# A change to a kernel

A Trainium2 kernel in raw Bass for eight cores. Each change is traced through the code before it is run; then its result is given, and at the end why.

## The inputs

From the reference program:

~~~python
kernel_name = 'mk_dlrm_tower_d1_rec_r8_9814b5'
~~~

The reference program's inputs, by name, type and shape, before any split over the cores:

~~~text
dense_ctx: float32 [2048, 16]
ids: int32 [2048, 40]
tbl_0: float32 [12500, 32]
tbl_1: float32 [1250, 32]
tbl_2: float32 [1000, 32]
tbl_3: float32 [12500, 32]
tbl_4: float32 [125000, 32]
tbl_5: float32 [125000, 32]
tbl_6: float32 [1000, 32]
tbl_7: float32 [125000, 32]
tbl_8: float32 [1250, 32]
tbl_9: float32 [1000, 32]
tbl_10: float32 [12500, 32]
tbl_11: float32 [1250, 32]
tbl_12: float32 [125000, 32]
tbl_13: float32 [12500, 32]
tbl_14: float32 [1250, 32]
tbl_15: float32 [1000, 32]
tbl_16: float32 [12500, 32]
tbl_17: float32 [12500, 32]
tbl_18: float32 [125000, 32]
tbl_19: float32 [12500, 32]
tbl_20: float32 [125000, 32]
tbl_21: float32 [1000, 32]
tbl_22: float32 [1000, 32]
tbl_23: float32 [1000, 32]
tbl_24: float32 [12500, 32]
tbl_25: float32 [12500, 32]
tbl_26: float32 [12500, 32]
tbl_27: float32 [1250, 32]
tbl_28: float32 [1000, 32]
tbl_29: float32 [1000, 32]
tbl_30: float32 [1000, 32]
tbl_31: float32 [12500, 32]
tbl_32: float32 [1000, 32]
tbl_33: float32 [1250, 32]
tbl_34: float32 [12500, 32]
tbl_35: float32 [1000, 32]
tbl_36: float32 [1000, 32]
tbl_37: float32 [1250, 32]
tbl_38: float32 [1000, 32]
tbl_39: float32 [12500, 32]
W_top1: float32 [796, 512]
b_top1: float32 [512]
W_top2: float32 [512, 256]
b_top2: float32 [256]
W_top3: float32 [256, 1]
L0_rec_W: float32 [780, 32, 32]
~~~

## The kernel

This version passes the check below. Lines that stand in the diff are not repeated here, as marked.

~~~python
import math
from contextlib import ExitStack
import numpy as np
import concourse.bass as bass
from concourse import mybir
from concourse.alu_op_type import AluOpType as ALU
F32 = mybir.dt.float32
I32 = mybir.dt.int32
ACT = mybir.ActivationFunctionType
CORES = 8
P = 128
FIELDS = 40
DIM = 32
PER = P // DIM
GROUPS = FIELDS // PER
BATCH = 2048
ROWS = BATCH // CORES
BT = ROWS // P
# ... lines 19 to 25 stand in the diff
SMALL = (2, 6, 9, 15, 21, 22, 23, 28, 29, 30, 32, 35, 36, 38, 1, 8, 11, 14, 27, 33)[:PER * HOT_GROUPS]
SMALL_ROWS = (1000,) * 14 + (1250,) * 6
HOT = len(SMALL)
GROUP_ROWS = [max(SMALL_ROWS[PER * g:PER * (g + 1)]) for g in range(HOT_GROUPS)]
CHUNKS = [-(-rows // P) for rows in GROUP_ROWS]
CHUNK_AT = [sum(CHUNKS[:g]) for g in range(HOT_GROUPS + 1)]
CHUNK_OF = [(g, c) for g in range(HOT_GROUPS) for c in range(CHUNKS[g])]
CHUNK_COLS = PER * DIM
TABLE_AT = [CHUNK_COLS * at for at in CHUNK_AT]
COLD = tuple(f for f in range(FIELDS) if f not in SMALL)
ORDER = [0] * FIELDS
for _i, _n in enumerate(HOT_AT):
    ORDER[PER * _n:PER * (_n + 1)] = SMALL[PER * _i:PER * (_i + 1)]
for _i, _n in enumerate(COLD_AT):
    ORDER[PER * _n:PER * (_n + 1)] = COLD[PER * _i:PER * (_i + 1)]
DIAGONAL = (((0, (1, 2)), (1, (3,))), ((2, (1, 3)), (3, (0,))))
TILES = 4
def all_units():
    halves = [(n, h) for n in range(GROUPS) for h in range(n)]
    at = [[] for _ in range(GROUPS)]
    waiting, diagonals = [], []
    for n in range(GROUPS):
        waiting += [(m, h) for m, h in halves if m == n]
        while len(waiting) > 1:
            two = sorted((waiting.pop(0), waiting.pop(0)), key=lambda x: x[1])
            at[n] += [("quad", two, 0), ("quad", two, 1)]
        if n % 2:
            diagonals.append(("diagonal", n - 1))
        if len(diagonals) == 2:
            at[n] += diagonals
            diagonals = []
    at[GROUPS - 1] += diagonals + [("half", half) for half in waiting]
    return at
# ... lines 59 to 74 stand in the diff
    if _u[0] == "quad":
        FIRST_COL.append(_cols if _u[2] == 0 else FIRST_COL[-1])
        _cols += 2 * P if _u[2] == 1 else 0
    else:
# ... lines 79 to 85 stand in the diff
    unit, out = UNIT_LIST[u], []
    for j in range(TILES):
        i, k = divmod(j, 2)
        if unit[0] == "quad":
            n, h = unit[1][k]
            q = 2 * unit[2] + i
            out.append((FIRST_COL[u] + P * k, [(q, PER * n + q, h, range(PER))]))
        elif unit[0] == "half":
            n, h = unit[1]
            out.append((FIRST_COL[u] + P * j, [(j, PER * n + j, h, range(PER))]))
        else:
            n = unit[1] + k
            out.append((FIRST_COL[u] + P * j, [(q, PER * n + q, n, places) for q, places in DIAGONAL[i]]))
    return out
def last_group(u):
    unit = UNIT_LIST[u]
# ... lines 102 to 131 stand in the diff
        self.slots = []
        self.free = [0.0] * T_RING
        self.pe, self.dve, self.act = START, 0.0, 0.0
# ... lines 135 to 170 stand in the diff
        self.product_at.append(self.dve)
        return self.dve
    def copied(self, length):
        self.act = max(self.act, self.pe + MATMUL_TO_OTHER) + length
        return self.act
    def could_start(self):
        out = []
# ... lines 178 to 217 stand in the diff
        return first
    def take(self, start, step):
# ... lines 220 to 296 stand in the diff
            return ctx.enter_context(nc.sbuf_tensor(name, shape, dt))
        def ps(name, shape):
# ... lines 299 to 305 stand in the diff
        table = sb("table", [P, TABLE_AT[-1]])
        gathered = sb("gathered", [P, len(COLD_AT), BT, P])
        emb = sb("emb", [P, GROUPS, ROWS])
        w_sb = sb("w_sb", [P, W_COLS])
        prod = sb("prod", [P, PROD_RING, TILES, ROWS])
# ... lines 311 to 317 stand in the diff
        h2 = sb("h2", [P, M2, ROWS])
        y = sb("y_sb", [1, ROWS])
        blank = sb("blank", [P, ROWS])
        blank2 = sb("blank2", [P, 1])
# ... lines 322 to 334 stand in the diff
        table_loaded = [sem(f"table_loaded{g}") for g in range(HOT_GROUPS)]
        dense_loaded = sem("dense_loaded")
        w_loaded = [sem(f"w_loaded{p}") for p in range(PIECES)]
        w1_loaded = sem("w1_loaded")
        w2_loaded = sem("w2_loaded")
# ... lines 340 to 346 stand in the diff
        drained = sem("drained")
# ... lines 348 to 357 stand in the diff
        a2_ready = sem("a2_ready")
        y_ready = sem("y_ready")
        y_copied = sem("y_copied")
        y_stored = sem("y_stored")
# ... lines 362 to 385 stand in the diff
            for i, n in enumerate(COLD_AT):
                for q in range(PER):
                    k = PER * n + q
                    for t in range(BT):
                        pace = GATHER_PACE[BT * (PER * i + q) + t]
                        if pace and pace != GATHER_PACE[BT * (PER * i + q) + t - 1]:
                            pool.wait_ge(p_ready, pace)
                        nc.gpsimd.indirect_dma_start(
                            gathered[:, i, t, DIM * q:DIM * (q + 1)], None, tables[ORDER[k]],
                            bass.IndirectOffsetOnAxis(ap=idx[:, t, k:k + 1], axis=0),
                        ).then_inc(gather_done[i], 16)
                        before = BT * (PER * i + q) + t
                        if before:
                            pool.wait_ge(paused, before)
                        nc.gpsimd.memset(pause[:, :], 0.0).then_inc(paused, 1)
        @block.tensor
# ... lines 402 to 417 stand in the diff
                slot_free(s)
# ... lines 419 to 436 stand in the diff
                q, f = fields[0][:2]
                rows = slice(DIM * q, DIM * (q + 1))
                if UNIT_LIST[u][0] != "quad":
                    rows = slice(P // 2 * (q // 2), P // 2 * (q // 2 + 1))
                return nc.tensor.matmul(t_ps[:, s % T_RING, j, :], w_sb[rows, col:col + P], emb[rows, f // PER, :],
                                        start=True, stop=True)
            def unit_ready(u):
                if u in FIRST_OF_PIECE:
                    pe.wait_ge(w_loaded[PIECE_OF[u]], 16)
                if u in FIRST_OF_GROUP:
                    pe.wait_ge(emb_ready, last_group(u) + 1)
            def fill_two(s, u):
                unit_ready(u)
                unit_ready(u + 1)
                if s[0] >= T_RING and not {SLOTS[i - T_RING][0] for i in s} <= {"unit"}:
                    slot_free(s[0])
                slot_free(s[1])
                if UNIT_LIST[u][0] == "quad":
                    tile(s[0], u, 0)
                    tile(s[0], u, 2)
                    tile(s[1], u + 1, 0)
                    tile(s[1], u + 1, 2)
                    tile(s[0], u, 1)
                    tile(s[0], u, 3).then_inc(t_ready, 1)
                    tile(s[1], u + 1, 1)
                    tile(s[1], u + 1, 3).then_inc(t_ready, 1)
                else:
                    for i in range(2):
                        tile(s[i], u + i, 0)
                        tile(s[i], u + i, 2)
# ... lines 467 to 522 stand in the diff
                        if k == M1 - 1:
                            last.then_inc(h2_ready, 1)
                for k in range(M2):
                    pe.wait_ge(a2_ready, k + 1)
# ... lines 527 to 532 stand in the diff
                elif step == "look_up":
# ... lines 534 to 569 stand in the diff
                    done = nc.scalar.activation(h2[:, m, :], t_ps[:, s2 % T_RING, 2 * m, :], ACT.Relu,
                                                bias=b2_sb[:, m:m + 1])
                    done._wait_ge(h2_ready, m + 1)
                    done.then_inc(a2_ready, 1)
                done = nc.scalar.copy(y[0:1, :], t_ps[0:1, s3 % T_RING, 0, :])
                done._wait_ge(y_ready, 1)
                done.then_inc(y_copied, 1)
                act.wait_ge(y_copied, 1)
# ... lines 578 to 591 stand in the diff
        @block.vector
        def _(dve):
# ... lines 594 to 606 stand in the diff
                                 (prod[:, u % PROD_RING, :, :], t_ps[:, s % T_RING, :, :]))
                if unit[0] == "quad":
                    h, g = (x[1] for x in unit[1])
                    second = emb[:, h:g + 1:max(g - h, 1), :].unsqueeze(1)
                elif unit[0] == "half":
                    second = emb[:, unit[1][1]:unit[1][1] + 1, :].unsqueeze(1)
                else:
                    second = emb[:, unit[1]:unit[1] + 2, :].unsqueeze(1)
# ... lines 615 to 639 stand in the diff
def pair_number(i, j):
    return i * FIELDS - i * (i + 1) // 2 + (j - i - 1)
def pair_of(first, second):
    return pair_number(min(first, second), max(first, second)), first > second
def build(shapes):
    nc = bass.Bass("TRN2", target_bir_lowering=False)
    aps = {k: nc.dram_tensor(k, shape, mybir.dt.from_np(dtype), kind="ExternalInput").ap()
           for k, (shape, dtype) in shapes.items()}
    out = nc.dram_tensor("y", (1, ROWS), F32, kind="ExternalOutput").ap()
    tower(nc, aps["ids"], aps["hot_ids"], aps["consts"], aps["hot_tables"], aps["dense_w"],
          {f: aps[f"tbl_{f}"] for f in COLD}, aps["weights"], aps["w1"], aps["w2"], out)
    return nc
def kernel(**inputs):
    from concourse.bass_utils import run_bass_kernel_spmd
    a = {k: np.asarray(v) for k, v in inputs.items()}
    pairs = a["L0_rec_W"]
    turned = pairs.transpose(0, 2, 1)
    weights = np.zeros((PER, DIM, W_COLS // DIM, DIM), np.float32)
    w1 = np.zeros((P, ZBLOCKS, H1), np.float32)
    for u in range(UNITS):
        for j, (col, fields) in enumerate(tile_pairs(u)):
            block, row = z_place(u, j)
            for q, field, h, places in fields:
                for p in places:
                    k, is_turned = pair_of(ORDER[field], ORDER[PER * h + p])
                    weights[q, :, col // DIM + p, :] = turned[k] if is_turned else pairs[k]
                    w1[row + p, block] = a["W_top1"][k]
    consts = np.zeros((P, CONSTS), np.float32)
    consts[np.arange(P), IDENT + np.arange(P)] = 1.0
# ... lines 669 to 675 stand in the diff
    hot_tables = np.zeros((P, TABLE_AT[-1]), np.float32)
    for i, f in enumerate(SMALL):
        g, q = divmod(i, PER)
        rows = np.zeros((CHUNKS[g] * P, DIM), np.float32)
        rows[:SMALL_ROWS[i]] = a[f"tbl_{f}"]
        for c in range(CHUNKS[g]):
            col = TABLE_AT[g] + CHUNK_COLS * c + DIM * q
            hot_tables[:, col:col + DIM] = rows[P * c:P * (c + 1)]
    shared = {
        "weights": weights.reshape(P, W_COLS),
        "w1": w1,
        "consts": consts,
        "hot_tables": hot_tables,
        "w2": np.ascontiguousarray(a["W_top2"].reshape(M1, P, H2).transpose(1, 0, 2)),
# ... lines 690 to 696 stand in the diff
    dense_w = [np.concatenate([dense_t[c], a["W_top1"][-DENSE:]], axis=1) for c in range(CORES)]
    maps = [{**shared, "ids": np.ascontiguousarray(ids[c]), "hot_ids": np.ascontiguousarray(hot_ids[c]),
             "dense_w": np.ascontiguousarray(dense_w[c])}
            for c in range(CORES)]
    nc = build({k: (v.shape, v.dtype) for k, v in maps[0].items()})
    r = run_bass_kernel_spmd(nc, maps, core_ids=list(range(CORES)))
    return np.concatenate([r.results[c]["y"].reshape(ROWS, 1) for c in range(CORES)])
~~~

## The check

Each version is built for the chip and then run in the instruction-level simulator with its race detector on. The run must end, and the outputs must be finite and agree with the reference within bounds. A version can fail by a data race, a semaphore race, a deadlock, NaN or inf, wrong values, a read of memory that it has not written, or a refusal by the build. The simulator fills memory that was never written with NaN and refuses most reads of bytes that still belong to an earlier tile.

## Change 1, to the kernel above

~~~diff
--- before.py
+++ after.py
@@ -19,7 +19,7 @@
 DENSE = 16
 H1, H2 = 512, 256
 M1, M2 = H1 // P, H2 // P
-KIND = "HHHGHGGHGG"
+KIND = "HHHGHGGGGG"
 HOT_AT = [n for n in range(GROUPS) if KIND[n] == "H"]
 COLD_AT = [n for n in range(GROUPS) if KIND[n] == "G"]
 HOT_GROUPS = len(HOT_AT)
@@ -59,16 +59,12 @@
 UNITS_AT = all_units()
 UNIT_LIST = [u for us in UNITS_AT for u in us]
 UNITS = len(UNIT_LIST)
-TWO_BLOCKS = 2 * P // (TILES * PER)
-LAST = UNITS // TWO_BLOCKS * TWO_BLOCKS
-ZBLOCKS = 2 * (UNITS // TWO_BLOCKS) + 1
-SELS = P // (4 * PER)
-assert UNITS - LAST == 2
+SELS = P // (TILES * PER)
+BLOCK_STARTS = [*range(0, UNITS, SELS)]
+BLOCK_ENDS = [*BLOCK_STARTS[1:], UNITS]
+ZBLOCKS = len(BLOCK_STARTS)
 def z_place(u, j):
-    if u >= LAST:
-        return ZBLOCKS - 1, DIM * j + PER * (u - LAST)
-    r = u % TWO_BLOCKS
-    return 2 * (u // TWO_BLOCKS) + j % 2, DIM * (2 * (r % 2) + j // 2) + PER * (r // 2)
+    return u // SELS, DIM * j + PER * (u % SELS)
 FIRST_COL = []
 _cols = 0
 for _u in UNIT_LIST:
@@ -79,7 +75,8 @@
         FIRST_COL.append(_cols)
         _cols += TILES * P
 W_COLS = _cols
-PIECES = 3
+PIECE_GROUPS = (3, 6, 7, 9)
+PIECES = len(PIECE_GROUPS)
 def end_col(u):
     return FIRST_COL[u] + (2 if UNIT_LIST[u][0] == "quad" else TILES) * P
 def tile_pairs(u):
@@ -102,30 +99,46 @@
     if unit[0] == "quad":
         return max(n for n, _ in unit[1])
     return unit[1][0] if unit[0] == "half" else unit[1] + 1
-PIECE_ENDS = []
-for _p in range(PIECES):
-    _want = W_COLS * (_p + 1) // PIECES
-    PIECE_ENDS.append(min((end_col(u) for u in range(UNITS) if end_col(u) >= _want), default=W_COLS))
-PIECE_ENDS[-1] = W_COLS
+PIECE_ENDS = [max(end_col(u) for u in range(UNITS) if last_group(u) <= n) for n in PIECE_GROUPS]
 PIECE_OF = [min(p for p in range(PIECES) if PIECE_ENDS[p] >= end_col(u)) for u in range(UNITS)]
 T_RING = 3
 PROD_RING = 6
 HOT_RING = 8
-WARM = 7
+WARM = 8
 PAUSE = 240
-EARLY, LATE = (0, 1), (2, 3)
-MIDDLE = 4
-HOT_IDS_AT = (12, 18, 26, 33, 80)
-TABLES_AT = (17, 23, 31, 39, 86)
-WEIGHTS_AT = (52, 70, 98)
-LAYER1_AT = 105
-GATHER_AT, GATHER_EVERY = 24, 4.3
-GATHER_BEHIND = 18
+QUARTERS = (0, 2, 1, 3)
+Z_BANK, TURN_BANK = 0, 1
+IDS_BYTES, TABLE_BYTES, CONST_BYTES = 4 * P * PER * ROWS, 4 * P * P, 4 * P * 400
+FIRST_LOAD, BYTES_EACH = 9.3, 115e3
+GATHER_BEHIND = 17
+GATHER_FIRST, GATHER_EACH, GATHER_LANDS = 15, 3.45, 10
 START = 15
 FILL, FILL_HALVES, DRAIN, TURN, MATMUL, CHANGE = 2.5, 4.6, 2.35, 1.5, 1.0, 0.45
 MATMUL_TO_OTHER, TO_MATMUL = 0.3, 0.45
-LAYER1_ROOM = 1.0
-ONE_HOT, PRODUCT, COPY, COPY2 = 1.7, 2.75, 1.1, 1.6
+LAYER1_ROOM, LAYER1_CHANGE = 0.6, 0.2
+FILL_DELAY = 0.6
+LENGTHS = {"look_up": 0.0, "turn": TURN, "drain_units": DRAIN}
+ONE_HOT, ONE_HOT_ACT, PRODUCT, COPY = 1.95, 4.8, 2.75, 1.1
+def load_order():
+    loads = [("first", 0, 4 * P * FIRST)]
+    for g in range(HOT_GROUPS):
+        if g == 3:
+            loads.append(("weights", 0, 4 * P * PIECE_ENDS[0]))
+        loads.append(("hot_ids", g, IDS_BYTES))
+        loads.append(("table", g, TABLE_BYTES * CHUNKS[g]))
+        if g == 0:
+            loads.append(("consts", 0, CONST_BYTES))
+    loads += [("weights", 1, 4 * P * (PIECE_ENDS[1] - PIECE_ENDS[0])), ("dense", 0, 4 * DENSE * (ROWS + H1)),
+              ("weights", 2, 4 * P * (PIECE_ENDS[2] - PIECE_ENDS[1])), ("w1", 0, 4 * P * ZBLOCKS * H1),
+              ("weights", 3, 4 * P * (PIECE_ENDS[3] - PIECE_ENDS[2])), ("w2", 0, 4 * P * M1 * H2)]
+    return loads
+FIRST = BT * FIELDS + max(CHUNKS) + 1
+LOADS = load_order()
+LANDS = {}
+_bytes = 0
+for _what, _i, _n in LOADS:
+    _bytes += _n
+    LANDS[_what, _i] = FIRST_LOAD + _bytes / BYTES_EACH
 class Plan:
     def __init__(self):
         self.order = [("warm",)]
@@ -135,36 +148,48 @@
         self.emb = []
         self.one_hots = []
         self.looked_up = []
+        self.gathers = []
         self.unit = 0
         self.undrained = []
         self.product_at = []
         self.z_at = {}
         self.z_free = 0.0
-        self.middle_out = None
-        layer1 = [("middle", k, m) for k in ("dense", *range(MIDDLE)) for m in LATE]
-        layer1 += [("early", k, m) for k in ("dense", *range(ZBLOCKS - 1)) for m in EARLY]
-        layer1 += [("late", k, m) for k in ("middle", *range(MIDDLE, ZBLOCKS - 1)) for m in LATE]
-        layer1 += [(kind, ZBLOCKS - 1, m) for kind, ms in (("early", EARLY), ("late", LATE)) for m in ms]
-        self.layer1 = layer1
+        self.turn_free = 0.0
+        self.layer1 = {m: ["dense", *range(ZBLOCKS)] for m in QUARTERS}
     def slot(self, *what):
         self.slots.append(what)
         return len(self.slots) - 1
     def slot_at(self, ahead=0):
         return max(self.free[(len(self.slots) + i) % T_RING] for i in range(ahead + 1))
+    def next_one_hot(self):
+        ready = LANDS["hot_ids", CHUNK_OF[len(self.one_hots)][0]]
+        k = len(self.one_hots) - HOT_RING
+        if k >= 0:
+            if k >= len(self.looked_up):
+                return None
+            ready = max(ready, self.looked_up[k])
+        return min((max(self.dve, ready) + ONE_HOT, "dve"), (max(self.act, ready) + ONE_HOT_ACT, "act"))
     def one_hots_before(self, time, want=math.inf):
         while len(self.one_hots) < min(CHUNK_AT[-1], want):
-            k = len(self.one_hots)
-            g, c = CHUNK_OF[k]
-            start = max(self.dve, HOT_IDS_AT[g])
-            if k >= HOT_RING:
-                if k - HOT_RING >= len(self.looked_up):
-                    return
-                start = max(start, self.looked_up[k - HOT_RING])
-            if start + ONE_HOT > time:
+            made = self.next_one_hot()
+            if made is None or made[0] > time:
                 return
-            self.dve = start + ONE_HOT
-            self.one_hots.append(self.dve)
-            self.order.append(("one_hot", g, c))
+            if made[1] == "dve":
+                self.dve = made[0]
+            else:
+                self.act = made[0]
+            self.order.append(("one_hot", made[1], *CHUNK_OF[len(self.one_hots)]))
+            self.one_hots.append(made)
+    def gathered_at(self, i):
+        for j in range(len(self.gathers), BT * PER * (i + 1)):
+            time = self.gathers[-1] + GATHER_EACH if j else GATHER_FIRST
+            pace = gather_pace(j)
+            if pace > len(self.product_at):
+                return math.inf
+            if pace:
+                time = max(time, self.product_at[pace - 1] + MATMUL_TO_OTHER)
+            self.gathers.append(time)
+        return self.gathers[BT * PER * (i + 1) - 1] + GATHER_LANDS
     def product(self, s):
         self.dve = max(self.dve, self.pe + MATMUL_TO_OTHER) + PRODUCT
         self.free[s % T_RING] = self.dve
@@ -178,40 +203,47 @@
         n = len(self.emb)
         if n < GROUPS and KIND[n] == "H":
             g = HOT_AT.index(n)
-            made = len(self.one_hots)
-            rest = max(self.dve, HOT_IDS_AT[g]) + ONE_HOT * (CHUNK_AT[g + 1] - made)
-            ready = [self.one_hots[k] if k < made else rest for k in range(CHUNK_AT[g], CHUNK_AT[g + 1])]
-            out.append((max(self.slot_at(), TABLES_AT[g], ready[-1] - len(ready) + 1), 1, ("look_up", n, g)))
+            ends = [x[0] for x in self.one_hots[CHUNK_AT[g]:CHUNK_AT[g + 1]]]
+            rest = CHUNK_AT[g + 1] - max(CHUNK_AT[g], len(self.one_hots))
+            if rest:
+                each = ONE_HOT * ONE_HOT_ACT / (ONE_HOT + ONE_HOT_ACT)
+                ends.append(max(min(self.dve, self.act), LANDS["hot_ids", g]) + ONE_HOT + each * (rest - 1))
+            ready = max(ends) - MATMUL * CHUNKS[g] + 1
+            out.append((max(self.slot_at(), LANDS["table", g], ready), 1, ("look_up", n, g)))
         elif n < GROUPS:
-            i = COLD_AT.index(n)
-            out.append((max(self.slot_at(), GATHER_AT + GATHER_EVERY * BT * PER * (i + 1)), 1, ("turn", n)))
+            out.append((max(self.turn_free, self.gathered_at(COLD_AT.index(n))), 1, ("turn", n)))
         u = self.unit
-        if u < UNITS and max(last_group(u), last_group(u + 1)) < n and len(self.undrained) < 2:
+        if u < UNITS and max(last_group(u), last_group(u + 1)) < n and len(self.undrained) < PROD_RING // 2:
             out.append((max(self.slot_at(1), self.emb[last_group(u)], self.emb[last_group(u + 1)],
-                            WEIGHTS_AT[PIECE_OF[u + 1]]), 0, ("fill_two", u)))
+                            LANDS["weights", PIECE_OF[u + 1]]), 0, ("fill_two", u)))
         if self.undrained:
             u, ready = self.undrained[0]
-            out.append((ready if u % TWO_BLOCKS else max(ready, self.z_free), 2, ("drain_units", u)))
-        ready = self.layer1_ready(u)
-        if ready is not None:
-            out.append((ready, 3, ("layer1",)))
+            out.append((max(ready, self.z_free), 2, ("drain_units", u)))
+        out.append((self.next_layer1()[0], 3, ("layer1",)))
         return [(max(self.pe, ready + TO_MATMUL), rank, step) for ready, rank, step in out if ready < math.inf]
-    def layer1_ready(self, u):
-        if not self.layer1:
-            return None
-        kind, k, m = self.layer1[0]
-        if kind == "early" and k == "dense":
-            return max(LAYER1_AT, self.middle_out)
+    def next_layer1(self):
+        return min(((self.piece_ready(ks[0], m), i, m) for i, (m, ks) in enumerate(self.layer1.items()) if ks),
+                   default=(math.inf, 0, 0))
+    def piece_ready(self, k, m):
         if k == "dense":
-            return LAYER1_AT
-        if k == "middle":
-            return self.slot_at() if u == UNITS else None
-        return self.z_at.get(k)
+            ready = max(LANDS["w1", 0], LANDS["dense", 0])
+        else:
+            ready = max(self.z_at.get(k, math.inf), LANDS["w1", 0])
+        if m == 3:
+            if self.unit < UNITS:
+                return math.inf
+            return ready if ("late",) in self.slots else max(ready, self.slot_at())
+        if m == 2 and len(self.emb) < GROUPS:
+            return math.inf
+        return max(ready, self.z_free if m == 1 else self.turn_free)
     def choose(self):
         steps = self.could_start()
         if not steps:
             return None
         first = min(steps, key=lambda x: (round(2 * x[0]), x[1]))
+        fill = next((x for x in steps if x[1] == 0), None)
+        if fill and first[1] in (1, 2) and first[0] + LENGTHS[first[2][0]] > fill[0] + FILL_DELAY:
+            return fill
         others = [x for x in steps if x[1] < 3]
         if first[1] == 3 and others and first[0] + LAYER1_ROOM > min(x[0] for x in others):
             first = min(others, key=lambda x: (round(2 * x[0]), x[1]))
@@ -220,77 +252,78 @@
         kind, *a = step
         if kind == "look_up":
             n, g = a
-            s = self.slot("turn", n)
+            s = self.slot("look_up", n)
             self.pe = start + CHANGE
             for k in range(CHUNK_AT[g], CHUNK_AT[g + 1]):
                 self.one_hots_before(math.inf, k + 1)
-                self.pe = max(self.pe, self.one_hots[k] + TO_MATMUL) + MATMUL
+                self.pe = max(self.pe, self.one_hots[k][0] + TO_MATMUL) + MATMUL
                 self.looked_up.append(self.pe + MATMUL_TO_OTHER)
-            self.order += [("look_up", s, g), ("out", s, n)]
+            self.order += [("look_up", s, g), ("looked_up_out", s, n)]
             self.free[s % T_RING] = self.copied(COPY)
             self.emb.append(self.act)
         elif kind == "turn":
-            s = self.slot("turn", a[0])
+            self.one_hots_before(start + TURN)
             self.pe = start + TURN
-            self.free[s % T_RING] = self.copied(COPY)
-            self.emb.append(self.act)
-            self.order += [("turn", s, a[0]), ("out", s, a[0])]
+            self.emb.append(self.copied(COPY))
+            self.turn_free = self.copied(COPY)
+            self.order += [("turn", a[0]), ("turned_out", a[0])]
         elif kind == "fill_two":
             u = a[0]
-            length = FILL if UNIT_LIST[u][0] == "quad" else FILL_HALVES
+            length, second = (FILL, 0.0) if UNIT_LIST[u][0] == "quad" else (FILL_HALVES / 2, FILL_HALVES / 2)
             self.one_hots_before(start + length)
             self.pe = start + length
             s = [self.slot("unit", u), self.slot("unit", u + 1)]
             self.order.append(("fill_two", s, u))
             self.product(s[0])
+            self.pe += second
             self.undrained.append((u, self.product(s[1])))
             self.unit += 2
         elif kind == "drain_units":
             u = self.undrained.pop(0)[0]
             self.pe = start + DRAIN
             self.order.append(("drain_units", u))
-            if (u + 2) % TWO_BLOCKS == 0 or u + 2 == UNITS:
-                blocks = sorted({z_place(u, j)[0] for j in range(TILES)})
-                self.order.append(("zout", blocks))
-                self.z_free = self.copied(COPY2)
-                self.z_at.update({k: self.z_free for k in blocks})
+            if u + 2 in BLOCK_ENDS:
+                self.order.append(("zout", u // SELS))
+                self.z_at[u // SELS] = self.copied(COPY)
+                self.z_free = self.copied(COPY) if u + 2 < UNITS else self.act
         else:
-            self.pe = start + CHANGE
+            self.pe = start + LAYER1_CHANGE
             others = [x[0] for x in self.could_start() if x[1] < 3]
-            while (ready := self.layer1_ready(self.unit)) is not None and ready <= self.pe:
+            while self.next_layer1()[0] <= self.pe:
                 if others and self.pe + MATMUL / 2 > min(others):
                     break
-                kind, k, m = self.layer1.pop(0)
+                m = self.next_layer1()[2]
+                if m == 3 and ("late",) not in self.slots:
+                    self.slot("late")
                 self.pe += MATMUL
-                if (k, m) == ("middle", LATE[0]):
-                    self.slot("late")
-                self.order.append(("layer1", kind, k, m))
-                if (kind, k, m) == ("middle", MIDDLE - 1, LATE[-1]):
-                    self.order.append(("middle_out",))
-                    self.middle_out = self.copied(COPY2)
+                self.order.append(("layer1", self.layer1[m].pop(0), m))
+def gather_pace(j):
+    first = next(u for u in range(UNITS) if last_group(u) >= COLD_AT[j // (BT * PER)])
+    return max(0, min(first, j - GATHER_BEHIND))
 def steps():
     plan = Plan()
     while (step := plan.choose()) is not None:
         plan.take(step[0], step[2])
-    assert plan.unit == UNITS and not plan.undrained and not plan.layer1
+    assert plan.unit == UNITS and not plan.undrained and not any(plan.layer1.values())
     plan.order.append(("layers23", plan.slot("layer2"), plan.slot("layer3")))
     return plan.order, plan.slots, [what for what in plan.slots if what[0] == "unit"], plan.product_at
 ORDERED, SLOTS, PRODUCTS, PRODUCT_AT = steps()
 assert PRODUCTS == [("unit", u) for u in range(UNITS)]
 SLOT_OF = [SLOTS.index(what) for what in PRODUCTS]
-ZOUTS = [x[1] for x in ORDERED if x[0] == "zout"]
-ZOUT_OF = {k: i for i, ks in enumerate(ZOUTS) for k in ks}
-assert [x[2] for x in ORDERED if x[0] == "out"] == list(range(GROUPS))
+assert [x[1] for x in ORDERED if x[0] == "zout"] == list(range(ZBLOCKS))
+assert [x[-1] for x in ORDERED if x[0] in ("looked_up_out", "turned_out")] == list(range(GROUPS))
 FIRST_OF_GROUP = [u for u in range(UNITS) if last_group(u) > max([last_group(v) for v in range(u)], default=-1)]
 LATE_SLOT = SLOTS.index(("late",))
-_layer1 = [x[1:] for x in ORDERED if x[0] == "layer1" and x[2] not in ("dense", "middle")]
-FIRST_OF_Z = [x for i, x in enumerate(_layer1) if ZOUT_OF[x[1]] not in [ZOUT_OF[y[1]] for y in _layer1[:i]]]
+_layer1 = [x[1:] for x in ORDERED if x[0] == "layer1"]
+FIRST_OF_Z = [next(x for x in _layer1 if x[0] == k) for k in range(ZBLOCKS)]
+FIRST_OF_QUARTER = [next(x for x in _layer1 if x[1] == m) for m in range(M1)]
+LAST_OF_QUARTER = [[x for x in _layer1 if x[1] == m][-1] for m in range(M1)]
+LAST_OF_TURN_BANK = [x for x in _layer1 if x[1] in (0, 2)][-1]
+ONE_HOTS = [x[1] for x in ORDERED if x[0] == "one_hot"]
+assert [x[2:] for x in ORDERED if x[0] == "one_hot"] == CHUNK_OF
+ONE_HOTS_MADE = [ONE_HOTS[:k + 1].count(ONE_HOTS[k]) for k in range(len(ONE_HOTS))]
 FIRST_OF_PIECE = [u for u in range(UNITS) if PIECE_OF[u] not in [PIECE_OF[v] for v in range(u)]]
-GATHER_PACE = []
-for _j in range(BT * PER * len(COLD_AT)):
-    _time = START + GATHER_EVERY * _j - GATHER_BEHIND
-    _first = next(u for u in range(UNITS) if last_group(u) >= COLD_AT[_j // (BT * PER)])
-    GATHER_PACE.append(min(_first, len([t for t in PRODUCT_AT if t <= _time])))
+GATHER_PACE = [gather_pace(j) for j in range(BT * PER * len(COLD_AT))]
 def tower(nc, ids, hot_ids, consts, hot_tables, dense_w, tables, weights, w1, w2, out):
     with ExitStack() as ctx:
         def sb(name, shape, dt=F32):
@@ -299,7 +332,8 @@
             return ctx.enter_context(nc.psum_tensor(name, shape, F32))
         def sem(name):
             return ctx.enter_context(nc.semaphore(name))
-        idx = sb("idx", [P, BT, FIELDS], I32)
+        first = sb("first", [P, FIRST], I32)
+        idx = first[:, 0:BT * FIELDS].rearrange("p (t f) -> p t f", t=BT)
         hot_idx = sb("hot_idx", [P, HOT_GROUPS, PER * ROWS], I32)
         one_hots = sb("one_hots", [P, HOT_RING, PER, ROWS])
         consts_sb = sb("consts_sb", [P, CONSTS])
@@ -311,7 +345,6 @@
         z = sb("z", [P, ZBLOCKS, ROWS])
         dense_sb = sb("dense_sb", [DENSE, ROWS + H1])
         dense, w1_dense = dense_sb[:, 0:ROWS], dense_sb[:, ROWS:]
-        middle_sb = sb("middle_sb", [P, len(LATE), ROWS])
         w1_sb = sb("w1_sb", [P, ZBLOCKS, H1])
         w2_sb = sb("w2_sb", [P, M1, H2])
         h1 = sb("h1", [P, M1, ROWS])
@@ -322,13 +355,16 @@
         pause = sb("pause", [P, PAUSE])
         ident = consts_sb[:, IDENT:IDENT + P]
         sel = consts_sb[:, SEL:SEL + SELS * DIM].rearrange("p (r m) -> p r m", r=SELS)
-        row_number = consts_sb[:, ROW:ROW + max(CHUNKS)]
+        row_number = first[:, BT * FIELDS:FIRST - 1].bitcast(F32)
+        one = first[:, FIRST - 1:FIRST].bitcast(F32)
         b1_sb = consts_sb[:, B1:B1 + M1]
         b2_sb = consts_sb[:, B2:B2 + M2]
         w3_sb = consts_sb[:, W3:W3 + M2]
         t_ps = ps("t_ps", [P, T_RING, TILES, ROWS])
-        h1_ps = ps("h1_ps", [P, M1 - len(LATE), ROWS])
-        z_ps = ps("z_ps", [P, 2, ROWS])
+        z_bank = ps("z_bank", [P, 2, ROWS])
+        turn_bank = ps("turn_bank", [P, 2, ROWS])
+        z_ps, turn_ps = z_bank[:, 0, :], turn_bank[:, 0, :]
+        h1_ps = [turn_bank[:, 1, :], z_bank[:, 1, :], turn_bank[:, 0, :], t_ps[:, LATE_SLOT % T_RING, 0, :]]
         idx_loaded = sem("idx_loaded")
         hot_loaded = [sem(f"hot_loaded{g}") for g in range(HOT_GROUPS)]
         consts_loaded = sem("consts_loaded")
@@ -340,7 +376,9 @@
         gather_done = [sem(f"gather_done{i}") for i in range(len(COLD_AT))]
         paused = sem("paused")
         blank_ready = sem("blank_ready")
-        hot_ready = sem("hot_ready")
+        dve_hot_ready = sem("dve_hot_ready")
+        act_hot_ready = sem("act_hot_ready")
+        act_distance = sem("act_distance")
         hot_used = sem("hot_used")
         t_ready = sem("t_ready")
         p_ready = sem("p_ready")
@@ -348,10 +386,11 @@
         turned = sem("turned")
         emb_ready = sem("emb_ready")
         z_out = sem("z_out")
-        middle_ready = sem("middle_ready")
-        middle_out = sem("middle_out")
+        z_free = sem("z_free")
+        turn_free = sem("turn_free")
         h1_ready = sem("h1_ready")
-        late_ready = sem("late_ready")
+        h1_second_ready = sem("h1_second_ready")
+        h1_last_ready = sem("h1_last_ready")
         b1_ready = sem("b1_ready")
         a1_ready = sem("a1_ready")
         h2_ready = sem("h2_ready")
@@ -362,24 +401,27 @@
         block = ctx.enter_context(nc.Block())
         @block.sync
         def _(sp):
-            def load_hot(g):
-                own = slice(TABLE_AT[g], TABLE_AT[g + 1])
-                sp.dma_start(hot_idx[:, g, :], hot_ids[g:g + 1, :].broadcast_to([P, PER * ROWS])).then_inc(hot_loaded[g], 16)
-                if g == 0:
+            def load(what, i):
+                own = slice(TABLE_AT[i], TABLE_AT[min(i + 1, HOT_GROUPS)]) if what == "table" else None
+                if what == "first":
+                    sp.dma_start(first[:, :], ids).then_inc(idx_loaded, 16)
+                elif what == "hot_ids":
+                    sp.dma_start(hot_idx[:, i, :], hot_ids[i:i + 1, :].broadcast_to([P, PER * ROWS])).then_inc(hot_loaded[i], 16)
+                elif what == "table":
+                    sp.dma_start(table[:, own], hot_tables[:, own]).then_inc(table_loaded[i], 16)
+                elif what == "consts":
                     sp.dma_start(consts_sb[:, :], consts).then_inc(consts_loaded, 16)
-                sp.dma_start(table[:, own], hot_tables[:, own]).then_inc(table_loaded[g], 16)
-            def load_weights(p):
-                first = PIECE_ENDS[p - 1] if p else 0
-                sp.dma_start(w_sb[:, first:PIECE_ENDS[p]], weights[:, first:PIECE_ENDS[p]]).then_inc(w_loaded[p], 16)
-            sp.dma_start(idx[:, :, :], ids).then_inc(idx_loaded, 16)
-            for g in range(HOT_GROUPS):
-                load_hot(g)
-            load_weights(0)
-            load_weights(1)
-            sp.dma_start(dense_sb[:, :], dense_w).then_inc(dense_loaded, 16)
-            sp.dma_start(w1_sb[:, :, :], w1).then_inc(w1_loaded, 16)
-            load_weights(2)
-            sp.dma_start(w2_sb[:, :, :], w2).then_inc(w2_loaded, 16)
+                elif what == "weights":
+                    first_col = PIECE_ENDS[i - 1] if i else 0
+                    sp.dma_start(w_sb[:, first_col:PIECE_ENDS[i]], weights[:, first_col:PIECE_ENDS[i]]).then_inc(w_loaded[i], 16)
+                elif what == "dense":
+                    sp.dma_start(dense_sb[:, :], dense_w).then_inc(dense_loaded, 16)
+                elif what == "w1":
+                    sp.dma_start(w1_sb[:, :, :], w1).then_inc(w1_loaded, 16)
+                else:
+                    sp.dma_start(w2_sb[:, :, :], w2).then_inc(w2_loaded, 16)
+            for what, i, _ in LOADS:
+                load(what, i)
         @block.gpsimd
         def _(pool):
             pool.wait_ge(idx_loaded, 16)
@@ -402,16 +444,15 @@
         def _(pe):
             def warm():
                 pe.wait_ge(blank_ready, 1)
-                for _ in range(WARM):
-                    nc.tensor.matmul(z_ps[:, 0, :], blank[:, 0:P], blank[:, :], start=True, stop=True)
+                for _ in range(WARM // 4):
+                    for half in (z_ps, h1_ps[1], turn_ps, h1_ps[0]):
+                        nc.tensor.matmul(half, blank[:, 0:P], blank[:, :], start=True, stop=True)
             def slot_free(s):
                 if s < T_RING:
                     return
                 what = SLOTS[s - T_RING]
-                if what[0] == "turn":
+                if what[0] == "look_up":
                     pe.wait_ge(emb_ready, what[1] + 1)
-                elif what[0] == "middle":
-                    pe.wait_ge(middle_out, 1)
                 else:
                     pe.wait_ge(p_ready, what[1] + 1)
             def look_up(s, g):
@@ -419,18 +460,22 @@
                 pe.wait_ge(table_loaded[g], 16)
                 for c in range(CHUNKS[g]):
                     k = CHUNK_AT[g] + c
-                    pe.wait_ge(hot_ready, k + 1)
+                    pe.wait_ge(dve_hot_ready if ONE_HOTS[k] == "dve" else act_hot_ready, ONE_HOTS_MADE[k])
                     for q in range(PER):
                         col = TABLE_AT[g] + CHUNK_COLS * c + DIM * q
                         last = nc.tensor.matmul(t_ps[DIM * q:DIM * (q + 1), s % T_RING, 0, :], table[:, col:col + DIM],
                                                 one_hots[:, k % HOT_RING, q, :], start=(c == 0), stop=(c == CHUNKS[g] - 1))
                     last.then_inc(hot_used, 1)
-            def turn(s, n):
+            def turn(n):
                 i = COLD_AT.index(n)
-                slot_free(s)
+                if i == 0:
+                    pe.wait_ge(consts_loaded, 16)
+                else:
+                    pe.wait_ge(turn_free, i)
                 pe.wait_ge(gather_done[i], 16 * PER * BT)
                 for t in range(BT):
-                    last = nc.tensor.transpose(t_ps[:, s % T_RING, 0, P * t:P * (t + 1)], gathered[:, i, t, :], ident)
+                    last = nc.tensor.matmul(turn_ps[:, P * t:P * (t + 1)], gathered[:, i, t, :], ident,
+                                            start=False, stop=True, skip_group_check=True)
                 last.then_inc(turned, 1)
             def tile(s, u, j):
                 col, fields = tile_pairs(u)[j]
@@ -467,56 +512,46 @@
                         tile(s[i], u + i, 1)
                         tile(s[i], u + i, 3).then_inc(t_ready, 1)
             def drain_units(u):
-                if u % TWO_BLOCKS == 0 and u:
-                    pe.wait_ge(z_out, u // TWO_BLOCKS)
+                if u in BLOCK_STARTS and u:
+                    pe.wait_ge(z_free, u // SELS)
                 pe.wait_ge(p_ready, u + 2)
-                if u < LAST:
-                    r = u % TWO_BLOCKS // 2
-                    for c in range(4):
-                        last = nc.tensor.matmul(z_ps[DIM * c:DIM * (c + 1), :, :], sel[:, r, :],
-                                                prod[:, (u + c // 2) % PROD_RING, 2 * (c % 2):2 * (c % 2) + 2, :],
-                                                start=(r == 0), stop=(r == SELS - 1))
-                else:
-                    for r in range(2):
-                        for j in range(TILES):
-                            last = nc.tensor.matmul(z_ps[DIM * j:DIM * (j + 1), 0, :], sel[:, r, :],
-                                                    prod[:, (u + r) % PROD_RING, j, :], start=(r == 0), stop=(r == 1))
+                for i in range(2):
+                    r = (u + i) % SELS
+                    for j in range(TILES):
+                        last = nc.tensor.matmul(z_ps[DIM * j:DIM * (j + 1), :], sel[:, r, :],
+                                                prod[:, (u + i) % PROD_RING, j, :], start=False,
+                                                stop=(u + i + 1 in BLOCK_ENDS), skip_group_check=True)
                 last.then_inc(drained, 1)
-            def layer1(kind, k, m):
-                i = m % len(LATE)
-                into = t_ps[:, LATE_SLOT % T_RING, i, :] if kind == "late" else h1_ps[:, i, :]
-                if (kind, k, i) == ("middle", "dense", 0):
+            def layer1(k, m, turns, blocks_out):
+                if m in (0, 2) and turns:
+                    pe.wait_ge(turn_free, turns)
+                if m == 1 and blocks_out:
+                    pe.wait_ge(*((z_free, blocks_out) if blocks_out < ZBLOCKS else (z_out, ZBLOCKS)))
+                if m == 3 and (k, m) == FIRST_OF_QUARTER[m]:
+                    slot_free(LATE_SLOT)
+                if (k, m) == _layer1[0]:
                     pe.wait_ge(w1_loaded, 16)
                     pe.wait_ge(dense_loaded, 16)
-                if (kind, k, i) == ("early", "dense", 0):
-                    pe.wait_ge(middle_out, 1)
-                if (k, i) == ("middle", 0):
-                    slot_free(LATE_SLOT)
                 if k == "dense":
                     pair = w1_dense[:, P * m:P * (m + 1)], dense
-                elif k == "middle":
-                    pair = ident, middle_sb[:, i, :]
                 else:
                     pair = w1_sb[:, k, P * m:P * (m + 1)], z[:, k, :]
-                    if (kind, k, m) in FIRST_OF_Z:
-                        pe.wait_ge(z_out, ZOUT_OF[k] + 1)
-                done = nc.tensor.matmul(into, *pair, start=(k in ("dense", "middle") and i == 0),
-                                        stop=(k == (MIDDLE if kind == "middle" else ZBLOCKS) - 1), skip_group_check=True)
-                if (kind, k, m) == ("middle", MIDDLE - 1, LATE[-1]):
-                    done.then_inc(middle_ready, 1)
-                elif (kind, k, m) == ("early", ZBLOCKS - 1, EARLY[-1]):
+                    if (k, m) in FIRST_OF_Z:
+                        pe.wait_ge(z_out, k + 1)
+                done = nc.tensor.matmul(h1_ps[m], *pair, start=(m == 3 and (k, m) == FIRST_OF_QUARTER[m]),
+                                        stop=((k, m) == LAST_OF_QUARTER[m]), skip_group_check=True)
+                if (k, m) == LAST_OF_TURN_BANK:
                     done.then_inc(h1_ready, 1)
-                elif (kind, k, m) == ("late", ZBLOCKS - 1, LATE[-1]):
-                    done.then_inc(late_ready, 1)
+                elif m == 1 and (k, m) == LAST_OF_QUARTER[m]:
+                    done.then_inc(h1_second_ready, 1)
+                elif m == 3 and (k, m) == LAST_OF_QUARTER[m]:
+                    done.then_inc(h1_last_ready, 1)
             def layers23(s2, s3):
                 pe.wait_ge(w2_loaded, 16)
                 slot_free(s2)
                 slot_free(s3)
                 for k in range(M1):
-                    if k in LATE:
-                        pe.wait_ge(b1_ready, LATE.index(k) + 1)
-                    else:
-                        pe.wait_ge(a1_ready, k + 1)
+                    pe.wait_ge((a1_ready, b1_ready)[k % 2], k // 2 + 1)
                     for m in range(M2):
                         last = nc.tensor.matmul(t_ps[:, s2 % T_RING, 2 * m, :], w2_sb[:, k, P * m:P * (m + 1)], h1[:, k, :],
                                                 start=(k == 0), stop=(k == M1 - 1))
@@ -527,6 +562,7 @@
                     last = nc.tensor.matmul(t_ps[0:1, s3 % T_RING, 0, :], w3_sb[:, k:k + 1], h2[:, k, :],
                                             start=(k == 0), stop=(k == M2 - 1))
                 last.then_inc(y_ready, 1)
+            blocks_out = turns = 0
             for step, *a in ORDERED:
                 if step == "warm":
                     warm()
@@ -534,36 +570,51 @@
                     look_up(*a)
                 elif step == "turn":
                     turn(*a)
+                    turns += 1
                 elif step == "fill_two":
                     fill_two(*a)
                 elif step == "drain_units":
                     drain_units(*a)
+                elif step == "zout":
+                    blocks_out += 1
                 elif step == "layer1":
-                    layer1(*a)
+                    layer1(*a, turns, blocks_out)
                 elif step == "layers23":
                     layers23(*a)
         @block.scalar
         def _(act):
-            def emb_out(s, n):
+            def looked_up_out(s, n):
                 done = nc.scalar.copy(emb[:, n, :], t_ps[:, s % T_RING, 0, :])
-                if KIND[n] == "H":
-                    done._wait_ge(hot_used, CHUNK_AT[HOT_AT.index(n) + 1])
-                else:
-                    done._wait_ge(turned, COLD_AT.index(n) + 1)
+                done._wait_ge(hot_used, CHUNK_AT[HOT_AT.index(n) + 1])
                 done.then_inc(emb_ready, 1)
-            def zout(blocks):
-                u = TWO_BLOCKS * (blocks[0] // 2 + 1) - 2 if len(blocks) == 2 else LAST
-                n = len(blocks)
-                done = nc.scalar.copy(z[:, blocks[0]:blocks[0] + n, :], z_ps[:, 0:n, :])
-                done._wait_ge(drained, u // 2 + 1)
+            def turned_out(n):
+                done = nc.scalar.copy(emb[:, n, :], turn_ps)
+                done._wait_ge(turned, COLD_AT.index(n) + 1)
+                done.then_inc(emb_ready, 1)
+                act.wait_ge(emb_ready, n + 1)
+                nc.scalar.copy(turn_ps, blank[:, :]).then_inc(turn_free, 1)
+            def one_hot(g, c):
+                k = CHUNK_AT[g] + c
+                here = one_hots[:, k % HOT_RING, :, :].rearrange("p q b -> p (q b)")
+                if c == 0 or "act" not in ONE_HOTS[CHUNK_AT[g]:k]:
+                    act.wait_ge(hot_loaded[g], 16)
+                if k >= HOT_RING:
+                    act.wait_ge(hot_used, k - HOT_RING + 1)
+                nc.scalar.activation(here, hot_idx[:, g, :], ACT.Abs, bias=row_number[:, c:c + 1],
+                                     scale=-1.0).then_inc(act_distance, 1)
+                act.wait_ge(act_distance, ONE_HOTS_MADE[k])
+                nc.scalar.activation(here, here, ACT.Relu, bias=one, scale=-1.0).then_inc(act_hot_ready, 1)
+            def zout(k):
+                done = nc.scalar.copy(z[:, k, :], z_ps)
+                done._wait_ge(drained, BLOCK_ENDS[k] // 2)
                 done.then_inc(z_out, 1)
-            def middle():
-                done = nc.scalar.copy(middle_sb[:, :, :], h1_ps[:, :, :])
-                done._wait_ge(middle_ready, 1)
-                done.then_inc(middle_out, 1)
+                if k + 1 < ZBLOCKS:
+                    act.wait_ge(z_out, k + 1)
+                    nc.scalar.copy(z_ps, blank[:, :]).then_inc(z_free, 1)
             def layers123(s2, s3):
-                for m in EARLY:
-                    done = nc.scalar.activation(h1[:, m, :], h1_ps[:, m, :], ACT.Relu, bias=b1_sb[:, m:m + 1])
+                act.wait_ge(consts_loaded, 16)
+                for m in (0, 2):
+                    done = nc.scalar.activation(h1[:, m, :], h1_ps[m], ACT.Relu, bias=b1_sb[:, m:m + 1])
                     done._wait_ge(h1_ready, 1)
                     done.then_inc(a1_ready, 1)
                 for m in range(M2):
@@ -578,14 +629,16 @@
                 act.dma_start(out, y[0:1, :]).then_inc(y_stored, 16)
             act.wait_ge(blank_ready, 1)
             nc.scalar.activation(blank2[:, :], blank[:, 0:1], ACT.Relu)
-            act.wait_ge(consts_loaded, 16)
+            act.wait_ge(idx_loaded, 16)
             for step, *a in ORDERED:
-                if step == "out":
-                    emb_out(*a)
+                if step == "one_hot" and a[0] == "act":
+                    one_hot(*a[1:])
+                elif step == "looked_up_out":
+                    looked_up_out(*a)
+                elif step == "turned_out":
+                    turned_out(*a)
                 elif step == "zout":
                     zout(*a)
-                elif step == "middle_out":
-                    middle()
                 elif step == "layers23":
                     layers123(*a)
             act.wait_ge(y_stored, 16)
@@ -594,13 +647,13 @@
             def one_hot(g, c):
                 k = CHUNK_AT[g] + c
                 if k == 0:
-                    dve.wait_ge(consts_loaded, 16)
-                if c == 0:
+                    dve.wait_ge(idx_loaded, 16)
+                if c == 0 or "dve" not in ONE_HOTS[CHUNK_AT[g]:k]:
                     dve.wait_ge(hot_loaded[g], 16)
                 if k >= HOT_RING:
                     dve.wait_ge(hot_used, k - HOT_RING + 1)
                 nc.vector.tensor_scalar(one_hots[:, k % HOT_RING, :, :].rearrange("p q b -> p (q b)"), hot_idx[:, g, :],
-                                        row_number[:, c:c + 1], None, ALU.is_equal).then_inc(hot_ready, 1)
+                                        row_number[:, c:c + 1], None, ALU.is_equal).then_inc(dve_hot_ready, 1)
             def product(u):
                 unit, s = UNIT_LIST[u], SLOT_OF[u]
                 result, first = (x.rearrange("p (i k) b -> p i k b", i=2) for x in
@@ -615,25 +668,24 @@
                 done = nc.vector.tensor_tensor(result, first, second.broadcast_to([P, 2, 2, ROWS]), ALU.mult)
                 done._wait_ge(t_ready, u + 1)
                 done.then_inc(p_ready, 1)
-            def layer1_out(s):
-                for i, m in enumerate(LATE):
-                    done = nc.vector.tensor_scalar(h1[:, m, :], t_ps[:, s % T_RING, i, :], b1_sb[:, m:m + 1], 0.0,
-                                                   ALU.add, ALU.max)
-                    done._wait_ge(late_ready, 1)
+            def layer1_out():
+                dve.wait_ge(consts_loaded, 16)
+                for m, ready in ((1, h1_second_ready), (3, h1_last_ready)):
+                    done = nc.vector.tensor_scalar(h1[:, m, :], h1_ps[m], b1_sb[:, m:m + 1], 0.0, ALU.add, ALU.max)
+                    done._wait_ge(ready, 1)
                     done.then_inc(b1_ready, 1)
             nc.vector.memset(blank[:, :], 0.0).then_inc(blank_ready, 1)
             for step, *a in ORDERED:
-                if step == "one_hot":
-                    one_hot(*a)
+                if step == "one_hot" and a[0] == "dve":
+                    one_hot(*a[1:])
                 elif step == "fill_two":
                     product(a[1])
                     product(a[1] + 1)
                 elif step == "layers23":
-                    layer1_out(LATE_SLOT)
+                    layer1_out()
 IDENT = 0
 SEL = IDENT + P
-ROW = SEL + SELS * DIM
-B1 = ROW + max(CHUNKS)
+B1 = SEL + SELS * DIM
 B2 = B1 + M1
 W3 = B2 + M2
 CONSTS = W3 + M2 + 3
@@ -669,7 +721,6 @@
     for r in range(SELS):
         for p in range(PER):
             consts[DIM * p:DIM * (p + 1), SEL + DIM * r + PER * r + p] = 1.0
-    consts[:, ROW:ROW + max(CHUNKS)] = np.arange(P)[:, None] + P * np.arange(max(CHUNKS))
     consts[:, B1:B1 + M1] = a["b_top1"].reshape(M1, P).T
     consts[:, B2:B2 + M2] = a["b_top2"].reshape(M2, P).T
     consts[:, W3:W3 + M2] = a["W_top3"].reshape(M2, P).T
@@ -690,7 +741,10 @@
     }
     for f in COLD:
         shared[f"tbl_{f}"] = np.ascontiguousarray(a[f"tbl_{f}"])
-    ids = a["ids"][:, list(ORDER)].reshape(CORES, BT, P, FIELDS).transpose(0, 2, 1, 3)
+    ids = a["ids"][:, list(ORDER)].reshape(CORES, BT, P, FIELDS).transpose(0, 2, 1, 3).reshape(CORES, P, -1)
+    row_number = np.ones((P, max(CHUNKS) + 1), np.float32)
+    row_number[:, :-1] = np.arange(P)[:, None] + P * np.arange(max(CHUNKS))
+    ids = np.concatenate([ids, np.broadcast_to(row_number.view(np.int32), (CORES, *row_number.shape))], axis=2)
     hot_ids = a["ids"][:, list(SMALL)].reshape(CORES, ROWS, HOT_GROUPS, PER).transpose(0, 2, 3, 1)
     hot_ids = hot_ids.reshape(CORES, HOT_GROUPS, PER * ROWS)
     dense_t = a["dense_ctx"].reshape(CORES, ROWS, DENSE).transpose(0, 2, 1)
~~~

### Trace

1. Hunks in order.
- KIND: four H groups (0, 1, 2, 4), six G groups (3, 5, 6, 7, 8, 9).
- `z_place`, `BLOCK_STARTS`, `BLOCK_ENDS`: one 256-column z block per 8 units.
- Weights: four pieces, cut by `PIECE_GROUPS`.
- Plan: load times, one-hots on ACT or DVE, `gather_pace`, `turn_free`, four layer-1 quarters, `undrained` limit of 3 pairs.
- Buffers: `first` holds idx, row numbers and 1.0; `middle_sb` is gone; PSUM gets `z_bank` and `turn_bank`.
- Semaphores: `dve_hot_ready`, `act_hot_ready`, `act_distance`, `z_free`, `turn_free`, `h1_second_ready`, `h1_last_ready`.
- SP: table-driven loads. PE: warm changes; turn, drain and layer1 (quarter 3's first matmul apart) use `start=False`. ACT: one-hots, zeroing copies. DVE: its share of one-hots, two h1 quarters. Host: ids widened, ROW removed from consts.

2. Counts. There are 45 halves, giving 22 pairs or 44 quad units, 5 diagonals and 1 half: UNITS = 50. SELS = 128/16 = 8, starts 0, 8, ..., 48, ZBLOCKS = 7, ends 8, ..., 48, 50. CHUNKS = 8, 8, 8, 10, so CHUNK_AT ends at 34. FIRST = 80 + 10 + 1 = 91. The host concatenates 80 + 11 columns. These agree.

3. Space. `t_ps` takes 3 x 4 KiB = 6 banks; the two new tensors take 2 KiB each, 8 banks in all. In SBUF, `gathered` grows by 1 KiB while the table and `hot_idx` shrink. No pressure.

4. `start=False` on `turn_ps` and `z_ps`: what bits and data do they meet? Warm runs 8//4 = 2 rounds over `(z_ps, h1_ps[1], turn_ps, h1_ps[0])` with `start=True`. By the Trainium skill's PSUM page, each start clears the bits of its whole bank. After the last round, z half 0 has data 0 with bits clear; half 1 has data 0 with bits set. `turn_bank` is the same.
The first drain matmul per quadrant overwrites and sets the bits; the second adds. Block 1 meets set bits over the zeros from `nc.scalar.copy(z_ps, blank[:, :])`. ACT writes leave bits alone, and the seed 0 is right either way. Quarters 0 and 1 add onto zero.
Quarter 2 reuses `turn_ps`: `piece_ready` returns inf for m == 2 until all groups are in emb, and `turned_out` zeroes after every turn, the sixth included. Quarter 3 alone uses start, in its own slot. Values hold.

5. Can ACT and PE meet in one bank? In `turn_bank`, layer1 m 0 or 2 runs `pe.wait_ge(turn_free, turns)`, and turn i waits `turn_free >= i`. Turn 3 waits for 3 increments, all previous ones. In `z_bank`, a drain at u = 24 waits `z_free >= 3`; m = 1 waits `z_free >= blocks_out`, or `z_out >= 7` after the last block, where only six z_free increments exist. Block 6 waits z_free 6, which is reached. Layer-1 matmuls issued before a turn or drain complete before it, as matmuls complete in program order.

6. ACT's own read-then-zero: the copy to emb increments `emb_ready`, `act.wait_ge(emb_ready, n + 1)` holds the zeroing, and the assert gives ascending n. `zout` likewise waits `z_out >= k+1`. `_wait_ge(drained, BLOCK_ENDS[k] // 2)` gives 4, 8, ..., 24, 25, matching 25 drains.

7. Who now waits for consts? The ACT and DVE early waits are gone. b1 and b2 are covered by the wait at `layers123` and in `layer1_out`. `ident` is covered at `i == 0`. But `drain_units` reads `sel` with no such wait. Could drain 0 precede turn 3? Units 0, 1 need groups 0 to 2 only.
From the plan: weights 0 lands at about 46.8, so fill 0 ends no earlier than about 49.8. Two products of 2.75 put drain 0 at 55.5 or later. The first turn is ready at 15 + 7 x 3.45 + 10 = 49.15. Unit 2 needs group 3, so no other fill competes. The turn comes first, at PE time about 53, ahead of fill 0 and so of drain 0. Hence the turn of group 3, with its `consts_loaded` wait, stands before the first drain in the PE stream. `w3_sb` comes later.

8. One-hots on ACT: `Abs(row - id)`, then `Relu(1 - d)`, is exactly 1 or 0 for integers. `act_distance` is waited at `ONE_HOTS_MADE[k]`, ACT's own count. Both engines wait `idx_loaded` before row numbers, and each waits `hot_loaded[g]` at its first chunk of a group. For k = 8 the slot is 0, with `hot_used >= 1`; for k = 33 it is slot 1, with `hot_used >= 26`, so chunk 25 was read. PE selects the semaphore by `ONE_HOTS[k]`, one producer each.

9. Deadlock through the longer group? Group 4's look-up has 10 chunks against ring 8. One-hot 32 waits `hot_used >= 25`, made by chunk 24 inside the same look-up, which PE can run since its one-hots precede. `looked_up_out` follows the one-hots on ACT. No cycle.

10. The prod ring: product u writes `u % 6` and waits only t_ready. With `len(self.undrained) < 3`, at most pairs u-4 and u-2 are undrained, so pair u-6 was drained earlier in PE order; fill u's t_ready implies it by in-order completion.

11. Slots: "late" is allocated only once unit == 50, then layer2 and layer3 follow. Their predecessors three back are units 47, 48, 49, so `what[1]` exists. `slot_free(LATE_SLOT)` precedes the start.

12. Weight pieces: diagonal 4 sits in `at[7]` with last group 5, so piece 1 reaches past the quads of group 7 and piece 2 is only the next diagonal. Ends stay ascending, and `FIRST_OF_PIECE` waits match.

13. Gather pace: min(first needing unit, j - 17). For group 3 it is 0; later it never asks for a unit that needs the group being gathered. The planner returns inf until such products exist. If the layer1 loop breaks with nothing taken, PE still advances 0.2, so planning ends.

14. Layer 1 to 2: DVE handles quarters 1 and 3, ACT 0 and 2. `(a1_ready, b1_ready)[k % 2], k // 2 + 1` gives a1 1, b1 1, a1 2, b1 2. `h1_ready` fires on the last matmul of the turn bank; h1_second fires after z_out 7, so DVE does not meet ACT in z_bank. w1 and dense waits stand at `_layer1[0]`.

15. Operands: ACT reads int32 and a bitcast [P, 1] bias, element-aligned. PSUM writes are fp32. `first` inside `product` is local, so the buffer's name in `tower` is not rebound. Whether the builder accepts every bitcast is not shown in these lines.

16. Weighing: no fault found. The riskiest access is the read of `sel` in drain 0, closed by `if i == 0: pe.wait_ge(consts_loaded, 16)` being scheduled earlier. Next is accumulation without start, closed by the warm order and zeroing copies. The forecast is a pass.

Verdict before the run: it passes the check (chance of passing: 84 in 100).

### Result

The version passed the check.

## Why change 1 passed

A near version failed with a data race:

~~~text
PsumBankConflict: PSUM bank conflict (core 0): DVE READ(z_bank) and the earlier PE WRITE(z_bank) both use PSUM bank 6, partitions 0-31, and nothing orders them: the earlier instruction is PE instruction #588 and engine DVE is only synchronized with PE instructions through #581.
Prior Instruction I-1032 :  PE Matmult out=[dt.float32@z_bank_set+256:[[512, 128], [1, 256]]] in=[dt.float32@z_set+1536:[[1792, 128], [1, 256]], dt.float32@w1_sb_set+3200:[[3584, 128], [1, 128]]] start_tensor_calc=False stop_tensor_calc=True tile_size=(128, 128) tile_position=(0, 0)  update:S[h1_dve_ready]++1
[cut]
~~~

From that version to this one (the hunks that bear on the fault; 4 others are left out):

~~~diff
--- before.py
+++ after.py
@@ -390,5 +390,6 @@
         turn_free = sem("turn_free")
         h1_ready = sem("h1_ready")
-        h1_dve_ready = sem("h1_dve_ready")
+        h1_second_ready = sem("h1_second_ready")
+        h1_last_ready = sem("h1_last_ready")
         b1_ready = sem("b1_ready")
         a1_ready = sem("a1_ready")
@@ -542,6 +543,8 @@
                 if (k, m) == LAST_OF_TURN_BANK:
                     done.then_inc(h1_ready, 1)
-                elif m in (1, 3) and (k, m) == LAST_OF_QUARTER[m]:
-                    done.then_inc(h1_dve_ready, 1)
+                elif m == 1 and (k, m) == LAST_OF_QUARTER[m]:
+                    done.then_inc(h1_second_ready, 1)
+                elif m == 3 and (k, m) == LAST_OF_QUARTER[m]:
+                    done.then_inc(h1_last_ready, 1)
             def layers23(s2, s3):
                 pe.wait_ge(w2_loaded, 16)
@@ -667,7 +671,7 @@
             def layer1_out():
                 dve.wait_ge(consts_loaded, 16)
-                for i, m in enumerate((1, 3)):
+                for m, ready in ((1, h1_second_ready), (3, h1_last_ready)):
                     done = nc.vector.tensor_scalar(h1[:, m, :], h1_ps[m], b1_sb[:, m:m + 1], 0.0, ALU.add, ALU.max)
-                    done._wait_ge(h1_dve_ready, i + 1)
+                    done._wait_ge(ready, 1)
                     done.then_inc(b1_ready, 1)
             nc.vector.memset(blank[:, :], 0.0).then_inc(blank_ready, 1)
~~~

The easiest place to break is the hand-over of quarter 1 from PE to DVE. Quarter 1 sits in `z_bank[:, 1, :]` and quarter 3 in a `t_ps` slot, and the plan chooses by readiness which one finishes first. The near version counted both on `h1_dve_ready`, and DVE waited for `i + 1`, so for quarter 1 it waited for a count of 1.

The message names PE #588. Its operands are `z_set+1536` = 6 x 256 and `w1_sb_set+3200` = 6 x 512 + 128, so it is k = 6, m = 1: quarter 1's last matmul, carrying its own increment. DVE was synchronized only through #581. The count of 1 had thus come from an earlier matmul, which can only be quarter 3's last, likely #581 itself. DVE then read `z_bank` while #588 was unordered.

In the passing version `h1_second_ready` is raised only by `m == 1 and (k, m) == LAST_OF_QUARTER[m]`, `h1_last_ready` only by quarter 3, and DVE uses `done._wait_ge(ready, 1)` with the matching one. Either finishing order is then safe.

The deciding rule comes from the code: where the plan may finish either producer first, a shared count does not say which one raised it. The PSUM page adds that PE and VectorE must not meet in one bank and quadrant, and that colliding reads mostly return wrong data. No chip run is shown.

The trace in hindsight. The forecast was right. Step 14 comes nearest. It notes that `h1_second` fires after z_out 7, but uses this only to keep DVE away from ACT in `z_bank`. It never asks whether quarter 3 could finish before quarter 1, which is where the near version failed against PE, and step 16 ranks the read of `sel` as the riskiest instead. The recount agrees: 50 units, 34 chunks, FIRST = 91, 7 z blocks, 25 drains, weights 0 landing at 46.8 and the first turn ready at 49.15. The pass settles step 15's doubt whether the builder accepts the bitcasts.

To carry over. When one engine consumes results that a planner may finish in either order, check that no wait takes a fixed position in a shared count, short of its total, for its own producer's: a semaphore only its own producer raises serves, or, like `h1_ready`, one raised only by the last matmul of them all.
